# A change to a kernel

A Trainium2 kernel in raw Bass. Each change is traced through the code before it is run; then its result is given, and at the end why.

## The inputs

From the reference program:

~~~python
kernel_name = 'mk_perceiver_d2_seqx_r4_be68a6'
~~~

The reference program's inputs, by name, type and shape:

~~~text
x: float32 [16, 64, 256]
ctx_1024: float32 [16, 1601, 256]
mask_BxS2_bf0: bool [16, 1601]
L0_xattn_Wq: float32 [256, 256]
L0_xattn_bq: float32 [256]
L0_xattn_Wk: float32 [256, 256]
L0_xattn_bk: float32 [256]
L0_xattn_Wv: float32 [256, 256]
L0_xattn_bv: float32 [256]
L0_xattn_Wo: float32 [256, 256]
L0_xattn_bo: float32 [256]
L0_xattn_rel_k: float32 [5, 16]
L0_xattn_rel_v: float32 [5, 16]
L0_attn_W_q: float32 [256, 256]
L0_attn_W_dkv: float32 [256, 64]
L0_attn_W_uk: float32 [64, 256]
L0_attn_W_uv: float32 [64, 256]
L0_attn_W_o: float32 [256, 256]
L0_attn_ln_gamma: float32 [64]
L0_attn_ln_beta: float32 [64]
L0_ffn_router_w: float32 [8, 256]
L0_ffn_router_b: float32 [8]
L0_ffn_w_up: float32 [8, 512, 256]
L0_ffn_w_down: float32 [8, 256, 512]
L0_ffn_shared_w_up: float32 [1, 512, 256]
L0_ffn_shared_w_down: float32 [1, 256, 512]
L1_xattn_Wq: float32 [256, 256]
L1_xattn_bq: float32 [256]
L1_xattn_Wkv: float32 [256, 512]
L1_xattn_bkv: float32 [512]
L1_xattn_Wout: float32 [256, 256]
L1_xattn_bout: float32 [256]
L1_attn_norm_in_w: float32 [256]
L1_attn_conv_w: float32 [256, 1, 4]
L1_attn_conv_b: float32 [256]
L1_attn_q_w: float32 [256, 1024]
L1_attn_k_w: float32 [256, 1024]
L1_attn_v_w: float32 [256, 1024]
L1_attn_out_w: float32 [1024, 256]
L1_attn_alpha_w: float32 [256, 1024]
L1_attn_alpha_b: float32 [1024]
L1_attn_beta_w: float32 [256, 16]
L1_attn_beta_b: float32 [16]
L1_attn_head_norm_w: float32 [16, 64]
L1_attn_u1_w: float32 [256, 64]
L1_attn_u1_b: float32 [64]
L1_attn_u2_w: float32 [64, 256]
L1_attn_u2_b: float32 [256]
L1_attn_ff_norm_w: float32 [256]
L1_attn_ff_w1: float32 [256, 1024]
L1_attn_ff_w3: float32 [256, 1024]
L1_attn_ff_w2: float32 [1024, 256]
L1_ffn_w_gate: float32 [704, 256]
L1_ffn_w_up: float32 [704, 256]
L1_ffn_w_down: float32 [256, 704]
~~~

## The kernel

This version passes the check below. Parts that the changes do not touch are left out, as marked.

~~~python
import numpy as np
import concourse.bass as bass
from concourse import mybir
from contextlib import ExitStack
F32 = mybir.dt.float32
BF16 = mybir.dt.bfloat16
U8 = mybir.dt.uint8
ALU = mybir.AluOpType
ACT = mybir.ActivationFunctionType
AXX = mybir.AxisListType.X
B, S, D = 16, 64, 256
S2 = 1601
H, HD = 16, 16
NT = B * S // 128
KC = D // 128
NCH = -(-S2 // 128)
CHK = [min(128, S2 - 128 * c) for c in range(NCH)]
NKB = -(-S2 // 512)
KBS = [(S2 + n) // NKB for n in range(NKB)][::-1]
KB0 = [sum(KBS[:n]) for n in range(NKB)]
RT = 4
RR = 128 // RT
HPT = RR // HD
NPR = 8 // RT
NEG = -1.0e30
E_MOE, F_MOE = 9, 512
RD = 4
class Bank:
# ... lines 29 to 31 left out
    def use(self, bank):
        self.local[bank] += 1
        return bank, self.local[bank]
    def value(self, bank, local):
        return self.base[bank] + self.stride[bank] * self.step + local
def loop(nc, eng, count):
    return nc.Fori(0, count, engines=bass.OrderedEngineSet([eng.engine]), hint_back_edge=True)
class Persistent:
    def __init__(self, nc, ctx, c):
        def sb(name, shape, dt=F32):
            return ctx.enter_context(nc.sbuf_tensor(name, shape, dt))
# ... lines 43 to 103 left out
def cross_attention(nc, g, n, ctx_t, w, rel=None, mask=None):
    tag = f"x{n}_"
    with nc.cleanup_on_exit(), ExitStack() as ctx:
        def sb(name, shape, dt=F32):
            return ctx.enter_context(nc.sbuf_tensor(tag + name, shape, dt))
        def sem(name):
            return nc.alloc_semaphore(tag + name)
# ... lines 111 to 122 left out
        qT = sb("qT", [128, 2, B * S])
# ... lines 124 to 128 left out
        V = sb("V", [128, 2, H, 32])
        PT = sb("PT", [128, 3, H * S])
        ones = sb("ones", [128, 128], BF16)
        mx = sb("mx", [128, H // 2, NKB])
        nm = sb("nm", [128, RT, RR])
        nmb = sb("nmb", [128, NPR, 128], BF16)
# ... lines 135 to 156 stand in the diff
            mT8 = sb("mT8", [128, B * NCH], U8)
            kbias = sb("kbias", [128, B, NCH])
            kbs = sb("kbs", [128, 2, NCH])
            mrow8 = sb("mrow8", [128, B * S2], U8)
            mb = sb("mb", [128, S2], BF16)
            mfirst = sb("mfirst", [128, 1])
        w_in, ctx_in = sem("w_in"), [[sem(f"ctx_in{p}{k}") for k in range(NKB)] for p in range(2)]
        set_v, set_p, zero_p = sem("set_v"), sem("set_p"), sem("zero_p")
# ... lines 165 to 171 stand in the diff
        dve_passed, pool_passed = sem("dve_passed"), sem("pool_passed")
        tab_done, kbs_done, e_done, rv_done = sem("tab_done"), sem("kbs_done"), sem("e_done"), sem("rv_done")
        ot_out, on_done = sem("ot_out"), sem("on_done")
        bvx_done, bias_full, bias_out = sem("bvx_done"), sem("bias_full"), sem("bias_out")
        PJ, SC, OT = [g.P[0], g.P[5], g.P[6]], g.P[1:1 + RT], g.P[7]
        WS = H * S // RT
        UN = 4 * NKB
        NSET = 4 if rel else 1
        class Schedule:
            def __init__(self, bank, ahead, attend, tail):
                self.D = bank.use(0) if rel and ahead else None
                self.K = [[bank.use(1 + gg) for gg in (0, 1)] for _ in range(NKB)] if ahead else None
                self.NM = bank.use(0) if attend else None
                self.V = [bank.use(0) for _ in range(NCH)] if attend else None
                self.DEN, self.WO = (bank.use(1), bank.use(2)) if tail else (None, None)
# ... lines 187 to 213 left out
        C_DEN, U_DEN = 2, 2
        C_WO, U_WO = 5, 6
        def later(b, k=1):
            return not (isinstance(b, int) and b < k)
        def rows(r):
            return slice(RR * r, RR * r + RR)
        block = ctx.enter_context(nc.Block())
        @block.sync
        def _(sp):
            loads = [(wq[:, :, :, :], w["wq"]), (wk[:, :, :, :], w["wk"]), (wv[:, :, :], w["wv"]),
                     (wo[:, :, :], w["wo"]), (bq[:, :], w["bq"]), (bk[:, :], w["bk"]), (bv[:, :], w["bv"]),
# ... lines 225 to 231 stand in the diff
            if rel:
                loads += [(hmask[:, :], g.c["hmask8"])]
            assert len(loads) == NLOAD, len(loads)
            for dst, src in loads:
                sp.dma_start(dst, src).then_inc(w_in, 16)
# ... lines 237 to 240 left out
            with sp.Fori(0, B // 2 - 1) as i:
                for p in (0, 1):
                    for k in range(NKB):
                        sp.wait_ge(s_full, (2 * i + p) * NCH + -(-(KB0[k] + KBS[k]) // 128))
                        sp.dma_start(cT[:, p, :, KB0[k]:KB0[k] + KBS[k]],
                                     ctx_t[bass.ds(2 * i + p + 2, 1), :, :, KB0[k]:KB0[k] + KBS[k]]
                                     .rearrange("a p c n -> p (a c) n")).then_inc(ctx_in[p][k], 16)
        @block.gpsimd
        def _(pool):
            pool.memset(V[:, :, :, :], 0.0).then_inc(zero_p, 1)
            pool.memset(ones[:, :], 1.0).then_inc(set_p, 1)
            pool.wait_ge(zero_p, 1)
            pool.memset(V[:, :, :, 16:17], 1.0).then_inc(set_p, 1)
            def body(bank, plan, i, p, flags):
                ahead, attend, tail = flags
                b = 2 * i + p
                if ahead:
# ... lines 258 to 273 stand in the diff
                            pool.wait_ge(free[pb], bank.value(pb, use))
                        pool.sem_inc(pool_passed, 1)
                        pool.tensor_copy(kbf[:, :, KB0[k]:KB0[k] + KBS[k]], kT[:, 1 - p, :, KB0[k]:KB0[k] + KBS[k]])\
                            .then_inc(kbf_done, 1)
                if attend and rel:
                    pool.wait_ge(exp_done, NCH * b + 1)
                    if later(b):
                        pool.wait_ge(rv_done, b)
                    for j in range(RD):
                        pool.tensor_tensor(
                            Ej[:, j, :].rearrange("p (h q) -> p h q", h=H),
                            PT[:, 2, :].rearrange("p (h q) -> p h q", h=H),
                            kmask[:, j, None, :].to_broadcast([128, H, S]), ALU.mult).then_inc(e_done, 1)
            pool.wait_ge(set_p, 2)
            pool.wait_ge(w_in, 16 * NLOAD)
            run(pool, body)
        @block.scalar
        def _(act):
            ln_scalar(act, g, n)
            act.wait_ge(w_in, 16 * NLOAD)
            for u in range(4):
                t, gg = divmod(u, 2)
                act.wait_ge(q_full, u + 1)
                act.activation(qT[:, gg, 512 * t:512 * t + 512], g.P[u][:, :], ACT.Identity,
                               bias=bq[:, gg:gg + 1]).then_inc(q_out, 1)
            def body(bank, plan, i, p, flags):
                ahead, attend, tail = flags
                b = 2 * i + p
                if ahead:
                    if later(b):
                        act.wait_ge(s_full, NCH * b)
                        act.wait_ge(kbf_done, NKB * b)
                    for k in range(NKB):
                        for gg in range(2):
                            pb, use = plan.K[k][gg]
                            act.wait_ge(full[pb], bank.value(pb, use))
                            act.activation(kT[:, 1 - p, gg, KB0[k]:KB0[k] + KBS[k]], PJ[pb][:, 0:KBS[k]],
                                           ACT.Identity, bias=bk[:, gg:gg + 1]).then_inc(free[pb], 1)
                    if mask:
                        if attend:
                            act.wait_ge(max_read, UN * (b + 1))
                        act.activation(mb[:, None, :], mrow8[:, None, bass.ds(S2 * (b + 1), S2)], ACT.Copy, scale=mfirst[:, :])\
                           .then_inc(mb_done, 1)
                if attend:
                    if mask:
                        act.wait_ge(kbs_done, b + 1)
                    for c in range(NCH):
                        slot = 2 if c == 0 else c % 2
                        if c == 0:
                            if later(b):
                                act.wait_ge(av_done, NCH * b)
                                if rel:
                                    act.wait_ge(e_done, RD * b)
# ... lines 327 to 329 left out
                        bias = kbs[0:CHK[c], p, c:c + 1] if mask else 0.0
                        act.activation(PT[0:CHK[c], slot, :].rearrange("p (r x) -> p r x", r=RT),
                                       g.PS[0:CHK[c], 1:1 + RT, 0:WS], ACT.Exp,
                                       scale=HD ** -0.5, bias=bias).then_inc(exp_done, 1)
                    if rel:
# ... lines 335 to 337 left out
                    if later(b):
# ... lines 339 to 343 left out
        def _(dve):
            ln_vector(dve, g, n)
            dve.wait_ge(w_in, 16 * NLOAD)
            dve.memset(nm[:, :, :], 0.0).then_inc(set_v, 1)
            if rel:
# ... lines 349 to 351 left out
            if rel:
                dve.tensor_copy(rmaskb[:, :, :], rmask[:, :, :]).then_inc(set_v, 1)
                dve.tensor_tensor(rdk[:, :], relk[:, 0:RD], relk[:, RD:RD + 1].to_broadcast([128, RD]), ALU.subtract)\
                   .then_inc(tab_done, 1)
                dve.tensor_tensor(rdv[:, :, :], relv[:, 0:RD, :], relv[:, RD:RD + 1, :].to_broadcast([128, RD, 32]),
                                  ALU.subtract).then_inc(set_v, 1)
                dve.wait_ge(tab_done, 1)
                dve.tensor_tensor(Rd[:, :, :], rdk[:, :, None].to_broadcast([128, RD, 8]),
                                  hmask[:, None, :].to_broadcast([128, RD, 8]), ALU.mult).then_inc(set_v, 1)
# ... lines 361 to 365 left out
            dve.wait_ge(q_out, 4)
            def body(bank, plan, i, p, flags):
                ahead, attend, tail = flags
                b = 2 * i + p
                if ahead:
                    if later(b):
                        dve.wait_ge(s_full, NCH * b)
                    if mask:
                        if later(b):
                            dve.wait_ge(exp_done, NCH * b)
                        dve.sem_inc(dve_passed, 1)
                        dve.tensor_copy(kbs[:, 1 - p:2 - p, :], kbias[:, bass.ds(b + 1, 1), :]).then_inc(kbs_done, 1)
# ... lines 378 to 389 stand in the diff
                    dve.tensor_copy(qbf[:, :, :, :], qbd[:, 1 - p, :, :, :]).then_inc(qbf_done, 1)
                    if rel:
                        pb, use = plan.D
# ... lines 393 to 400 stand in the diff
                    dve.reciprocal(rec[:, :], PJ[pb][:, 0:4 * S]).then_inc(free[pb], 1)
                    dve.wait_ge(free[pb], bank.value(pb, use))
                    dve.tensor_tensor(oN[:, :, :], oT[:, :, :], rec[:, :].rearrange("p (j q) -> p j q", j=4), ALU.mult)\
                       .then_inc(on_done, 1)
                def add_output():
                    pb, use = plan.WO
                    dve.wait_ge(full[pb], bank.value(pb, use))
                    if not later(b, 2):
                        dve.wait_ge(bias_out, 2)
                    tile = i if p else i - 1
                    x = g.X[64 * (1 - p):64 * (1 - p) + 64, bass.ds(tile, 1), :]
                    dve.tensor_tensor(x, x, PJ[pb][64 * (1 - p):64 * (1 - p) + 64, None, 0:D], ALU.add)\
                       .then_inc(free[pb], 1)
                def maximum(u):
                    kb, k = divmod(u, 4)
                    dve.wait_ge(max_full, UN * (b + 1) + u + 1)
                    dve.reduce_max(mx[:, H0[k]:H0[k] + 3:2, kb], g.PS[:, 5:7, 0:KBS[kb]], AXX).then_inc(max_read, 1)
                if attend:
                    pb, use = plan.NM
                    dve.wait_ge(full[pb], bank.value(pb, use))
                    dve.tensor_tensor(nmb[:, :, :], PJ[pb][:, None, 0:128].to_broadcast([128, NPR, 128]),
                                      pmask[:, :, None].to_broadcast([128, NPR, 128]), ALU.mult).then_inc(free[pb], 1)
                for c in range(NCH) if attend else ():
                    pb, use = plan.V[c]
                    dve.wait_ge(full[pb], bank.value(pb, use))
                    if later(b) or c >= 2:
                        dve.wait_ge(av_done, NCH * b + (c - 1 if c >= 2 else 0))
                    dve.tensor_copy(V[0:CHK[c], c % 2, :, 0:HD],
                                    PJ[pb][0:CHK[c], 0:D].rearrange("p (h d) -> p h d", h=H)).then_inc(free[pb], 1)
# ... lines 430 to 437 left out
                if ahead:
                    for u in range(UN) if not attend else ():
                        maximum(u)
                    dve.wait_ge(max_read, UN * (b + 2))
                    if attend:
                        pb, use = plan.NM
                        dve.wait_ge(full[pb], bank.value(pb, use))
                    dve.tensor_reduce(nm[:, :, 0:NPR], mx[:, :, :].rearrange("p (r j) k -> p r j k", r=RT), AXX, ALU.max,
                                      negate=True).then_inc(nm_done, 1)
                    if not attend:
# ... lines 448 to 453 left out
                if tail and not attend:
# ... lines 455 to 458 left out
        def _(pe):
            ln_tensor(pe, g, n)
            pe.wait_ge(w_in, 16 * NLOAD)
            xnt_ready(pe, g, n)
            for u in range(4):
                t, gg = divmod(u, 2)
                for c in range(KC):
                    last = pe.matmul(g.P[u][:, :], wq[:, c, gg, :], g.XNT[:, c, 512 * t:512 * t + 512],
                                     start=c == 0, stop=c == KC - 1)
                last.then_inc(q_full, 1)
            pe.wait_ge(bvx_done, 2 if rel else 1)
# ... lines 470 to 474 left out
            pe.wait_ge(q_out, 4)
            def body(bank, plan, i, p, flags):
                ahead, attend, tail = flags
                b = 2 * i + p
                def take(where):
                    pb, use = where
                    if not (isinstance(bank.value(pb, use), int) and bank.value(pb, use) <= 1):
                        pe.wait_ge(free[pb], bank.value(pb, use) - 1)
# ... lines 483 to 486 left out
                def maximum(u):
                    kb, k = divmod(u, 4)
                    keys = slice(KB0[kb], KB0[kb] + KBS[kb])
                    if u == 0:
                        pe.wait_ge(qbf_done, b + 2)
                        if rel:
                            pe.wait_ge(dxb_done, 2 * (b + 2))
                        if mask:
                            pe.wait_ge(mb_done, b + 2)
                        for pb, use in plan.K[NKB - 1]:
                            pe.wait_ge(free[pb], bank.value(pb, use))
                    if k == 0:
                        pe.wait_ge(kbf_done, NKB * (b + 1) + kb + 1)
                    if tail and u in (U_DEN, U_WO):
                        pb, use = plan.DEN if u == U_DEN else plan.WO
                        pe.wait_ge(free[pb], bank.value(pb, use))
                    if u:
                        pe.wait_ge(max_read, UN * (b + 1) + u)
                    more = rel and kb == 0
                    for x in (0, 1) if mask else ():
                        r = (H0[k] + 2 * x) // 2
                        pe.matmul(g.P[5 + x][:, 0:KBS[kb]], ones[rows(r), :], mb[rows(r), keys], start=True, stop=False,
                                  skip_group_check=True)
                    for x in (0, 1):
                        r, gg = divmod(H0[k] + 2 * x, 2)
                        last = pe.matmul(g.P[5 + x][:, 0:KBS[kb]], qbf[rows(r), gg, :, :].rearrange("p i q -> p (i q)"),
                                         kbf[rows(r), gg, keys], start=not mask, stop=not more, skip_group_check=True)
                    for jj in (0, 1) if more else ():
                        for x in (0, 1):
                            hp = H0[k] + 2 * x
                            last = pe.matmul(g.P[5 + x][:, 0:128], Dxb[:, jj, 128 * hp:128 * hp + 128], rmaskb[:, jj, :],
                                             start=False, stop=jj == 1, skip_group_check=True)
                    last.then_inc(max_full, 1)
                def denominators():
                    pb = take(plan.DEN)
                    if ahead:
                        pe.wait_ge(max_read, UN * (b + 1) + U_DEN)
                    pe.wait_ge(ot_out, b)
                    pe.matmul(PJ[pb][:, 0:4 * S], selden[:, :], oT[:, :, :].rearrange("p j q -> p (j q)"),
                              start=True, stop=True).then_inc(full[pb], 1)
                def output():
                    pb = take(plan.WO)
                    if ahead:
                        pe.wait_ge(max_read, UN * (b + 1) + U_WO)
                    pe.wait_ge(on_done, b)
                    for j in range(4):
                        last = pe.matmul(PJ[pb][64 * (1 - p):64 * (1 - p) + 64, 0:D], oN[:, j, :], wo[:, j, :],
                                         start=j == 0, stop=j == 3)
                    last.then_inc(full[pb], 1)
                def attend_values(c):
                    pe.wait_ge(exp_done, NCH * b + c + 1)
                    pb, use = plan.V[c]
                    pe.wait_ge(free[pb], bank.value(pb, use))
                    if c == 0 and later(b):
# ... lines 541 to 544 left out
                    for h in range(H):
                        r = 32 * (h % 4)
                        last = pe.matmul(OT[r:r + 32, S * (h // 4):S * (h // 4) + S], V[0:CHK[c], c % 2, h, :],
                                         PT[0:CHK[c], slot, S * h:S * h + S], start=c == 0 and h < 4,
                                         stop=c == NCH - 1 and not rel, skip_group_check=True)
                    last.then_inc(av_done, 1)
                def scores(c):
                    if c or later(b):
                        pe.wait_ge(exp_done, NCH * b + c)
                    more = rel and c == 0
                    for r in range(RT):
                        pe.matmul(SC[r][0:CHK[c], 0:WS], ones[rows(r), 0:CHK[c]],
                                  nmb[rows(r), :, :].rearrange("p j q -> p (j q)"), start=True, stop=False, skip_group_check=True)
                    for gg in (0, 1):
                        for r in range(RT):
                            last = pe.matmul(SC[r][0:CHK[c], HPT * S * gg:HPT * S * gg + HPT * S],
# ... lines 561 to 580 stand in the diff
                    for k in range(NKB):
                        context_in(k, 1)
                        for gg in range(2):
                            pb = take(plan.K[k][gg])
                            for c in range(KC):
                                last = pe.matmul(PJ[pb][:, 0:KBS[k]], wk[:, c, gg, :],
# ... lines 587 to 589 left out
                if attend:
                    pe.wait_ge(nm_done, b + 1)
                    pb = take(plan.NM)
                    for r in range(RT):
                        last = pe.matmul(PJ[pb][rows(r), 0:128], nm[:, r, :], g.ident[:, :], start=True, stop=True)
                    last.then_inc(full[pb], 1)
                    for c in range(NCH):
                        pb = take(plan.V[c])
                        for cc in range(KC):
                            last = pe.matmul(PJ[pb][0:CHK[c], 0:D], cT[:, p, cc, 128 * c:128 * c + CHK[c]],
                                             wv[:, cc, :], start=cc == 0, stop=cc == KC - 1)
                        last.then_inc(full[pb], 1)
                        if ahead and c in EARLY:
                            maximum(EARLY[c])
                        if c == 0:
# ... lines 605 to 611 stand in the diff
                        if ahead and c in LATE:
                            maximum(LATE[c])
                        if tail and c == C_DEN:
                            denominators()
                        if tail and c == C_WO:
                            output()
                    attend_values(NCH - 1)
                    if rel:
                        pe.wait_ge(e_done, RD * (b + 1))
                        for j in range(RD):
                            for r in range(4):
                                ej = Ej[:, j, :].rearrange("p (k r q) -> p r k q", r=4, q=S)[:, r]
                                last = pe.matmul(OT[32 * r:32 * r + 32, 0:4 * S], rdv[:, j, :], ej,
                                                 start=False, stop=j == RD - 1, skip_group_check=True)
                        last.then_inc(rv_done, 1)
                for u in range(UN) if ahead and not attend else ():
                    maximum(u)
                if tail and not attend:
# ... lines 630 to 634 left out
def latent_attention(nc, g, n, w):
    tag = f"l{n}_"
    with nc.cleanup_on_exit(), ExitStack() as ctx:
        def sb(name, shape, dt=F32):
            return ctx.enter_context(nc.sbuf_tensor(tag + name, shape, dt))
        def sem(name):
            return nc.alloc_semaphore(tag + name)
# ... lines 642 to 653 left out
        qT, kT = sb("qT", [128, KC, B * S]), sb("kT", [128, KC, B * S])
# ... lines 655 to 660 left out
        V = sb("V", [128, 2, 8, 32])
# ... lines 662 to 666 left out
        p_full, q_out, lat_out = sem("p_full"), sem("q_out"), sem("lat_out")
# ... lines 668 to 672 left out
        qbd_done, v_done = sem("qbd_done"), sem("v_done")
# ... lines 674 to 698 left out
        def later(b, k=1):
            return not (isinstance(b, int) and b < k)
        block = ctx.enter_context(nc.Block())
        @block.sync
        def _(sp):
            for dst, src in ((wq[:, :, :], w["W_q"]), (wd[:, :, :], w["W_dkv"]), (wuk[:, :], w["W_uk"]),
# ... lines 705 to 707 left out
                sp.dma_start(dst, src).then_inc(w_in, 16)
        @block.gpsimd
        def _(pool):
            pool.wait_ge(w_in, 16 * NL)
            pool.wait_ge(q_out, NT)
# ... lines 713 to 715 left out
            def body(i, p, ahead, attend):
                b = 2 * i + p
                if ahead:
                    if later(b):
                        pool.wait_ge(s_full, b)
                    pool.tensor_tensor(
                        qbd[:, 1 - p, :, :].rearrange("p c (h q) -> p c h q", h=8),
                        qT[:, :, None, bass.ds(S * (b + 1), S)].to_broadcast([128, KC, 8, S]),
                        hmask[:, None, :, None].to_broadcast([128, KC, 8, S]), ALU.mult).then_inc(qbd_done, 1)
                    if later(b):
                        pool.wait_ge(av_full, b)
                    pool.tensor_tensor(V[:, 1 - p, :, :].rearrange("p n (o d) -> p n o d", o=2),
                                       vn[:, bass.ds(b + 1, 1), :].rearrange("p a (n o d) -> p (a n) o d", o=2, d=HD),
# ... lines 729 to 731 left out
        def _(act):
            ln_scalar(act, g, n)
            act.wait_ge(w_in, 16 * NL)
            for t in range(NT):
                act.wait_ge(p_full, t + 1)
                act.activation(qn[:, t, :], g.P[t][:, 0:D], ACT.Copy).then_inc(q_out, 1)
# ... lines 738 to 746 left out
            for k in range(8):
                act.wait_ge(t_full, k + 1)
                dst = qT if k < 4 else kT
                act.activation(dst[:, :, 256 * (k % 4):256 * (k % 4) + 256],
                               g.P[k][:, :].rearrange("p (c n) -> p c n", c=KC), ACT.Copy).then_inc(t_out, 1)
            def body(i, p, ahead, attend):
                b = 2 * i + p
                if attend:
                    act.wait_ge(tr_full, b + 1)
                    if later(b):
# ... lines 757 to 762 left out
                if attend:
                    act.wait_ge(av_full, b + 1)
                    if later(b):
# ... lines 766 to 770 left out
        def _(dve):
            ln_vector(dve, g, n)
            for t in range(NT):
                dve.wait_ge(q_out, t + 1)
# ... lines 775 to 799 left out
            def body(i, p, ahead, attend):
                b = 2 * i + p
                if ahead:
# ... lines 803 to 809 left out
                    dve.reduce_max(m[:, :], x, AXX).then_inc(step, 1)
# ... lines 811 to 813 left out
                    dve.reduce_sum(den[:, :], x, AXX).then_inc(step, 1)
# ... lines 815 to 824 left out
        def _(pe):
# ... lines 826 to 836 left out
            pe.wait_ge(q_out, NT)
# ... lines 838 to 870 left out
            def body(i, p, ahead, attend):
                b = 2 * i + p
                if ahead:
                    pe.wait_ge(qbd_done, b + 2)
# ... lines 875 to 902 left out
NR = 8
FC = F_MOE // 128
def moe(nc, g, n, w):
    tag = f"e{n}_"
    with nc.cleanup_on_exit(), ExitStack() as ctx:
        def sb(name, shape, dt=F32):
            return ctx.enter_context(nc.sbuf_tensor(tag + name, shape, dt))
        def sem(name):
            return nc.alloc_semaphore(tag + name)
# ... lines 912 to 932 left out
        def _(sp):
            for dst, src in ((wr[:, :, :], w["wr"]), (br[:, :], w["br"]), (tri[:, :, :], g.c["tri"])):
                sp.dma_start(dst, src).then_inc(w_in, 16)
            def load(q, e):
                sp.dma_start(wu[:, q, :, :], w["up"][bass.ds(e, 1)].rearrange("a p c n -> p (a c) n")).then_inc(wu_in[q], 16)
                sp.dma_start(wd[:, q, :, :], w["down"][bass.ds(e, 1)].rearrange("a p c n -> p (a c) n")).then_inc(wd_in[q], 16)
# ... lines 939 to 961 left out
        def _(dve):
# ... lines 963 to 968 left out
            dve.reduce_max(m[:, :], pr[:, :, :], AXX).then_inc(acc, 1)
# ... lines 970 to 1062 left out
    link(dve.tensor_reduce(am, src, AXX, ALU.max, apply_absolute_value=True))
# ... lines 1064 to 1080 left out
def fp4_mlp(nc, g, n, w):
    tag = f"f{n}_"
    with nc.cleanup_on_exit(), ExitStack() as ctx:
        def sb(name, shape, dt=F32):
            return ctx.enter_context(nc.sbuf_tensor(tag + name, shape, dt))
        def sem(name):
            return nc.alloc_semaphore(tag + name)
# ... lines 1088 to 1116 left out
        def later(t, k=1):
            return not (isinstance(t, int) and t < k)
# ... lines 1119 to 1168 left out
        def _(dve):
# ... lines 1170 to 1180 left out
            def body(t, ahead):
# ... lines 1182 to 1195 left out
                quantize(dve, step, base + 2, (signs, PIECES + 2 + 2 * t + (1 if ahead else 0)),
                         blocks(h[:, :]), blocks(hq[:, 0:I4]), buf,
                         (lambda: dve.wait_ge(th_full, 2 * t)) if later(t) else None)
# ... lines 1199 to 1269 left out
        self.sem, self.names, self.at = sem, list(names), 0
# ... lines 1271 to 1276 left out
def delta_rule(nc, g, n, w):
    tag = f"d{n}_"
    with nc.cleanup_on_exit(), ExitStack() as ctx:
        def sb(name, shape, dt=F32):
            return ctx.enter_context(nc.sbuf_tensor(tag + name, shape, dt))
        def sem(name):
            return nc.alloc_semaphore(tag + name)
# ... lines 1284 to 1290 left out
        idq = sb("idq", [128, S])
# ... lines 1292 to 1303 left out
        X, XT = XX[:, 0], XX[:, 1]
# ... lines 1305 to 1308 left out
        V = sb("V", [128, 2, HP, DK])
# ... lines 1310 to 1332 left out
        PE = Steps(sem("pe_steps"), ["qT", "kT", "kbT"] + [f"D{f}" for f in F] + [f"M0{f}" for f in F]
# ... lines 1334 to 1338 left out
        AP = Steps(sem("act_pre"), ["q", "k", "qq", "kk", "nrm", "a", "v"])
        AC = Steps(sem("act_steps"), ["qT", "kbT"]
# ... lines 1341 to 1362 left out
        def _(sp):
# ... lines 1364 to 1370 left out
            for dst, src in loads:
                sp.dma_start(dst, src).then_inc(w_in, 16)
# ... lines 1373 to 1375 left out
        def _(pool):
# ... lines 1377 to 1380 left out
            def tile(t, first):
# ... lines 1382 to 1384 left out
                for l in range(LV - 1):
                    m = 1 << l
                    nb = S // (2 * m)
                    for f in F:
                        pool.wait_ge(DV.sem, DV.reached(f"T{l + 1}", t))
# ... lines 1390 to 1490 left out
        def _(dve):
# ... lines 1492 to 1510 left out
            dve.tensor_copy(idqb[:, :], idq[:, :]).then_inc(setup, 1)
# ... lines 1512 to 1621 left out
        def _(pe):
# ... lines 1623 to 1695 left out
            def levels(t, first):
                def after(steps, name):
                    pe.wait_ge(steps.sem, steps.reached(name, t))
                    pe.sem_inc(pe_passed, 1)
# ... lines 1700 to 1730 left out
                for l in range(LV):
                    for f in F:
# ... lines 1733 to 1742 left out
                        PE.mark(heads(g.P[2 + f], lambda r, hp: C[l][r, f, hp, :],
                                      lambda r, hp: idq[r, :] if l == 0 else Y[r, f, hp, :] if l == 1 else X[r, f, hp, :],
                                      start=False, stop=True, skip_group_check=True), f"Y{l}{f}")
# ... lines 1746 to 1789 left out
def gated_mlp(nc, g, n, w):
    tag = f"g{n}_"
    with nc.cleanup_on_exit(), ExitStack() as ctx:
        def sb(name, shape, dt=F32):
            return ctx.enter_context(nc.sbuf_tensor(tag + name, shape, dt))
        def sem(name):
            return nc.alloc_semaphore(tag + name)
# ... lines 1797 to 1809 left out
        def _(sp):
            for dst, src in ((w1[:, :, :], w["w1"]), (w3[:, :, :], w["w3"]), (w2[:, :, :], w["w2"]), (fw[:, :], w["fw"])):
                sp.dma_start(dst, src).then_inc(w_in, 16)
# ... lines 1813 to 1854 left out
        def _(pe):
# ... lines 1856 to 1864 left out
            for th in (0, 1):
                for fc in range(FFC):
                    k = FFC * th + fc
                    for bank, wt, full in ((k % 2, w1, h1_full), (2 + k % 2, w3, h3_full)):
                        if k >= 2:
                            pe.wait_ge(h_out, k - 1)
                        for c in range(KC):
                            last = pe.matmul(g.P[bank], wt[:, c, 128 * fc:128 * fc + 128], g.XNT[:, c, 512 * th:512 * th + 512],
# ... lines 1873 to 1882 left out
def _chunked(w):
    k, m = w.shape
    return np.ascontiguousarray(w.reshape(k // 128, 128, m).transpose(1, 0, 2))
def _tiled(w):
    w = w.reshape(w.shape[:-1] + (RT, 2, HPT, HD))
    return np.ascontiguousarray(np.moveaxis(w, -3, -4).reshape(w.shape[:-4] + (2, 128)))
def _spread(w):
    out = np.zeros((4, 32, 4) + w.shape[1:], w.dtype)
    out[:, 0:HD] = np.moveaxis(w.reshape((4, 4, HD) + w.shape[1:]), 0, 2)
    return out.reshape((128, 4) + w.shape[1:])
def _attention_weights(wq, bq, wk, bk, wv, bv, wo, bo):
    return {
        "wq": _tiled(_chunked(wq)), "wk": _tiled(_chunked(wk)), "wv": _chunked(wv), "wo": _spread(wo),
        "bq": np.ascontiguousarray(_tiled(bq).T), "bk": np.ascontiguousarray(_tiled(bk).T),
        "bv": _spread(bv), "bo": np.tile(bo[None], (128, 1)),
    }
def _constants():
    p = np.arange(128)
    rel = np.clip(p[:, None] - np.arange(S)[None], -2, 2) + 2
# ... lines 1902 to 1907 stand in the diff
        sibling[:, lv] = (p[:, None] % S) >> lv == (i[None] >> lv) - 1
# ... lines 1909 to 1915 stand in the diff
        "causal": np.where(np.arange(S)[None] <= p[:, None] % S, 0.0, NEG),
        "tri": np.tile(np.tril(np.ones((NR, NR)), -1)[None], (128, 1, 1)),
        "eps6": np.full((128, 1), 1e-6), "bones": (p[:, None] // 64 == p[None] // 64) / 64.0,
        "bdm": p[:, None] // 64 == np.arange(2)[None], "dm": idq,
        "cm": -sibling, "cos": np.cos(angles), "sin": np.sin(angles),
    }
    c = {k: np.ascontiguousarray(v).astype(np.float32) for k, v in c.items()}
    return c | {"pm": sibling.astype(bool)}
def _arrays(i):
# ... lines 1925 to 1933 left out
    a["rel_k"] = np.tile(rk.T, (128 // HD, 1))
    relv = np.zeros((128, RD + 1, 32), rv.dtype)
    relv[:, :, 0:HD] = rv[None]
    a["rel_v"] = relv
    v4 = np.zeros((4, 32, 1), rv.dtype)
    v4[:, 0:HD, 0] = rv[None, RD]
# ... lines 1940 to 1945 left out
    a["la_gamma"], a["la_beta"] = (np.tile(i["L0_attn_ln_" + k][None], (128, 1)) for k in ("gamma", "beta"))
    up = np.concatenate([i["L0_ffn_w_up"], i["L0_ffn_shared_w_up"]])
    down = np.concatenate([i["L0_ffn_w_down"], i["L0_ffn_shared_w_down"]])
    a["mo_up"] = up.transpose(0, 2, 1).reshape(E_MOE, KC, 128, F_MOE).transpose(0, 2, 1, 3)
    a["mo_down"] = down.transpose(0, 2, 1).reshape(E_MOE, FC, 128, D).transpose(0, 2, 1, 3)
    a["mo_wr"] = _chunked(i["L0_ffn_router_w"].T)
    a["mo_br"] = np.tile(i["L0_ffn_router_b"][None], (128, 1))
    p5 = {k[8:]: v for k, v in i.items() if k.startswith("L1_attn_")}
    def columns(v):
        return np.moveaxis(v.reshape((KC, 128) + v.shape[1:]), 0, 1)
    a["db_qk"] = np.stack([_chunked(p5["q_w"]), _chunked(p5["k_w"])], 2)
# ... lines 1957 to 1960 left out
    a["db_u2b"], a["db_bb"] = np.tile(p5["u2_b"][None], (128, 1)), np.tile(p5["beta_b"][None], (128, 1))
    a["db_nw"], a["db_cb"], a["db_fw"] = columns(p5["norm_in_w"]), columns(p5["conv_b"]), columns(p5["ff_norm_w"])
    a["db_cw"] = columns(p5["conv_w"][:, 0])
    a["db_ab"], a["db_hnw"] = p5["alpha_b"].reshape(HP, 128).T, p5["head_norm_w"].reshape(HP, 128).T
    gu = np.zeros((2, IC * 128, D), i["L1_ffn_w_gate"].dtype)
    gu[0, :I4], gu[1, :I4] = i["L1_ffn_w_gate"], i["L1_ffn_w_up"]
    a["fp_gu"] = gu.reshape(2 * IC, 128, D).transpose(1, 0, 2)
    a["fp_down"] = np.pad(i["L1_ffn_w_down"], ((0, 0), (0, IP - I4))).reshape(KC, 128, IP).transpose(1, 0, 2)
    m = i["mask_BxS2_bf0"]
    mt = np.zeros((B, NCH * 128), bool)
# ... lines 1971 to 1975 left out
    return {k: np.ascontiguousarray(v) for k, v in a.items()}
def build_program(nc, i, out):
    def group(prefix):
        return {k[len(prefix):]: v for k, v in i.items() if k.startswith(prefix)}
    with ExitStack() as ctx:
        g = Persistent(nc, ctx, group("c_"))
        load_x(nc, g, i["x"])
        cross_attention(nc, g, 0, i["ctx"], group("xa0_"), rel={"k": i["rel_k"], "v": i["rel_v"], "v4": i["rel_v4"]})
        latent_attention(nc, g, 1, group("la_"))
        moe(nc, g, 2, group("mo_"))
        cross_attention(nc, g, 3, i["ctx"], group("xa1_"), mask={"T": i["mask_T"], "row": i["mask_row"]})
# ... lines 1987 to 1990 left out
def kernel(**inputs):
    import concourse.bacc as bacc
    from concourse.bass_utils import run_bass_kernel_spmd
    arrays = _arrays({k: np.asarray(v) for k, v in inputs.items()})
# ... lines 1995 to 1999 left out
    y = np.asarray(r.results[0]["out"])
    return y.transpose(1, 0, 2).reshape(B, S, D)
~~~

## The check

Each version is built for the chip and then run in the instruction-level simulator with its race detector on. The run must end, and the outputs must be finite and agree with the reference within bounds. A version can fail by a data race, a semaphore race, a deadlock, NaN or inf, wrong values, a read of memory that it has not written, or a refusal by the build. The simulator fills memory that was never written with NaN and refuses most reads of bytes that still belong to an earlier tile.

## Change 1, to the kernel above

~~~diff
--- before.py
+++ after.py
@@ -135,22 +135,24 @@
         oT = sb("oT", [128, 4, S])
         rec = sb("rec", [128, 4 * S])
         oN = sb("oN", [128, 4, S])
-        NLOAD = 18 if rel else 14
+        NLOAD = 20 if rel else 14
         if rel:
             hmask = sb("hmask", [128, 8])
             relk = sb("relk", [128, RD + 1])
             rdk = sb("rdk", [128, RD])
             Rd = sb("Rd", [128, RD, 8])
-            qs = sb("qs", [128, 2, S])
             relv = sb("relv", [128, RD + 1, 32])
             rdv = sb("rdv", [128, RD, 32])
             rv4 = sb("rv4", [128, 1])
             rmask = sb("rmask", [128, 2, 128])
             rmaskb = sb("rmaskb", [128, 2, 128], BF16)
             kmask = sb("kmask", [128, RD, S])
-            idq = sb("idq", [128, S])
+            idq = sb("idq", [128, 2, S])
+            idq8 = sb("idq8", [128, 8])
+            selj = sb("selj", [128, RD])
+            Dj = sb("Dj", [128, 2, H, RD])
             Ds = sb("Ds", [128, 2, H])
-            Dx = sb("Dx", [128, 2, 2, H * S])
+            Dx = sb("Dx", [128, 2, 2, H * 8])
             Dxb = sb("Dxb", [128, 2, H * S], BF16)
             Ej = sb("Ej", [128, RD, H * S])
         if mask:
@@ -165,7 +167,7 @@
         full = [sem("proj_full"), sem("pair_full0"), sem("pair_full1")]
         free = [sem("proj_free"), sem("pair_free0"), sem("pair_free1")]
         q_full, q_out = sem("q_full"), sem("q_out")
-        qs_done, qbd_done, qbf_done = sem("qs_done"), sem("qbd_done"), sem("qbf_done")
+        ds_done, qbd_done, qbf_done = sem("ds_done"), sem("qbd_done"), sem("qbf_done")
         dx_done, dxb_done, kbf_done = sem("dx_done"), sem("dxb_done"), sem("kbf_done")
         max_full, max_read, nm_done, mb_done = sem("max_full"), sem("max_read"), sem("nm_done"), sem("mb_done")
         s_full, exp_done, av_done = sem("s_full"), sem("exp_done"), sem("av_done")
@@ -225,7 +227,8 @@
                      (bo[:, :], w["bo"]), (hmt[:, :], g.c["hmt"]), (pmask[:, :], g.c["pmask"]), (selden[:, :], g.c["selden"])]
             if rel:
                 loads += [(relk[:, :], rel["k"]), (relv[:, :, :], rel["v"]), (rv4[:, :], rel["v4"]),
-                          (rmask[:, :, :], g.c["rmask"]), (kmask[:, :, :], g.c["kmask"]), (idq[:, :], g.c["idq"])]
+                          (rmask[:, :, :], g.c["rmask"]), (kmask[:, :, :], g.c["kmask"]), (idq[:, :, :], g.c["idqr"]),
+                          (idq8[:, :], g.c["idq8"]), (selj[:, :], g.c["selj"])]
             if mask:
                 loads += [(mT8[:, :], mask["T"]), (mrow8[:, :], mask["row"].to_broadcast([128, B * S2])),
                           (mfirst[:, :], g.c["mfirst"])]
@@ -258,16 +261,18 @@
                     if attend:
                         pool.wait_ge(max_full, UN * (b + 1))
                     if rel:
-                        pb, use = plan.D
-                        pool.wait_ge(free[pb], bank.value(pb, use))
+                        pool.wait_ge(ds_done, b + 2)
                         if later(b):
                             pool.wait_ge(s_full, NCH * (b - 1) + 1)
+                        pool.tensor_tensor(
+                            Dx[:, 1 - p, :, :].rearrange("p j (h q) -> p (j h) q", h=H),
+                            Ds[:, :, :].rearrange("p j h -> p (j h)")[:, :, None].to_broadcast([128, 2 * H, 8]),
+                            idq8[:, None, :].to_broadcast([128, 2 * H, 8]), ALU.mult).then_inc(dx_done, 1)
                         for jj in (0, 1):
-                            for dst, done in ((Dx[:, 1 - p, jj, :], dx_done), (Dxb[:, jj, :], dxb_done)):
-                                pool.tensor_tensor(
-                                    dst.rearrange("p (h q) -> p h q", h=H),
-                                    Ds[:, jj, :, None].to_broadcast([128, H, S]),
-                                    idq[:, None, :].to_broadcast([128, H, S]), ALU.mult).then_inc(done, 1)
+                            pool.tensor_tensor(
+                                Dxb[:, jj, :].rearrange("p (h q) -> p h q", h=H),
+                                Ds[:, jj, :, None].to_broadcast([128, H, S]),
+                                idq[:, jj, None, :].to_broadcast([128, H, S]), ALU.mult).then_inc(dxb_done, 1)
                     for k in range(NKB):
                         for gg in (0, 1):
                             pb, use = plan.K[k][gg]
@@ -378,12 +383,6 @@
                     dve.tensor_tensor(qbd[:, 1 - p, :, :, :],
                                       qT[:, :, None, bass.ds(S * (b + 1), S)].to_broadcast([128, 2, HPT, S]),
                                       hmt[:, None, :, None].to_broadcast([128, 2, HPT, S]), ALU.mult).then_inc(qbd_done, 1)
-                    if rel:
-                        if attend:
-                            pb, use = plan.D
-                            dve.wait_ge(max_full, UN * (b + 1))
-                        dve.sem_inc(dve_passed, 1)
-                        dve.tensor_copy(qs[:, :, :], qT[:, :, bass.ds(S * (b + 1), S)]).then_inc(qs_done, 1)
                     dve.wait_ge(qbd_done, b + 2)
                     if attend:
                         dve.wait_ge(max_full, UN * (b + 1))
@@ -393,8 +392,11 @@
                         dve.wait_ge(full[pb], bank.value(pb, use))
                         if attend:
                             dve.wait_ge(dxb_done, 2 * (b + 1))
-                        dve.tensor_copy(Ds[:, :, :], PJ[pb][:, 0:2 * H].rearrange("p (j h) -> p j h", j=2))\
-                           .then_inc(free[pb], 1)
+                        dve.tensor_tensor(Dj[:, :, :, :].rearrange("p a h j -> p a j h"),
+                                          PJ[pb][:, 0:2 * RD * H].rearrange("p (a j h) -> p a j h", a=2, j=RD),
+                                          selj[:, None, :, None].to_broadcast([128, 2, RD, H]), ALU.mult).then_inc(free[pb], 1)
+                        dve.wait_ge(free[pb], bank.value(pb, use))
+                        dve.reduce_sum(Ds[:, :, :], Dj[:, :, :, :], AXX).then_inc(ds_done, 1)
                 def denominators():
                     pb, use = plan.DEN
                     dve.wait_ge(full[pb], bank.value(pb, use))
@@ -561,20 +563,24 @@
                                              kT[rows(r), p, gg, 128 * c:128 * c + CHK[c]],
                                              qbd[rows(r), p, gg, :, :].rearrange("p i q -> p (i q)"),
                                              start=False, stop=not more, skip_group_check=True)
-                    for jj in (0, 1) if more else ():
-                        for r in range(RT):
-                            last = pe.matmul(SC[r][0:CHK[c], 0:WS], rmask[:, jj, :], Dx[:, p, jj, WS * r:WS * r + WS],
-                                             start=False, stop=jj == 1, skip_group_check=True)
+                    for n8 in range(2 * RT) if more else ():
+                        jj, turn = divmod(n8, RT)
+                        for t in range(RT):
+                            r = (t + turn) % RT
+                            out = SC[r][:, 0:WS].rearrange("p (h a t q) -> p h a t q", h=4, a=2, t=4)[:, :, jj, t]
+                            last = pe.matmul(out, rmask[rows(t), jj, :], Dx[rows(t), p, jj, 32 * r:32 * r + 32]
+                                             .rearrange("p (h q) -> p h q", h=4), start=False, stop=n8 == 2 * RT - 1,
+                                             skip_group_check=True)
                     last.then_inc(s_full, 1)
                 if ahead:
                     if rel:
                         pb = take(plan.D)
-                        pe.wait_ge(qs_done, b + 2)
-                        for jp in (0, 1):
+                        for jj in (0, 1):
                             for gg in range(2):
-                                out = PJ[pb][64 * jp:64 * jp + 64, 0:2 * H].rearrange("p (j r g i) -> p g j r i", j=2, r=RT, g=2)
-                                last = pe.matmul(out[:, gg], qs[:, gg, :],
-                                                 Rd[:, jp:RD:2, :].rearrange("p j (r i) -> p j r i", r=RT), start=True, stop=True)
+                                out = PJ[pb][:, RD * H * jj:RD * H * jj + RD * H].rearrange("p (j r g i) -> p g j r i", j=RD, r=RT, g=2)
+                                q = qT[:, gg, S * (b + 1) + 32 * jj:S * (b + 1) + 32 * jj + 32].rearrange("p (t q) -> p t q", t=4)
+                                last = pe.matmul(out[:, gg], q[:, :, None, :].to_broadcast([128, 4, RD, 8]),
+                                                 Rd[:, :, :].rearrange("p j (r i) -> p j r i", r=RT), start=True, stop=True)
                         last.then_inc(full[pb], 1)
                     if attend:
                         pe.wait_ge(max_read, UN * (b + 1))
@@ -605,7 +611,7 @@
                             pb, use = plan.NM
                             pe.wait_ge(free[pb], bank.value(pb, use))
                             if rel:
-                                pe.wait_ge(dx_done, 2 * (b + 1))
+                                pe.wait_ge(dx_done, b + 1)
                         scores(c)
                         if c:
                             attend_values(c - 1)
@@ -1902,6 +1908,8 @@
     half = np.arange(HR, dtype=np.float32) / np.float32(HR)
     angles = (p[:, None] % S).astype(np.float32) * (np.float32(1) / np.float32(10000) ** half)[None]
     idq = p[:, None] % S == np.arange(S)[None]
+    row_j, row_q = p // 8 % RD, np.stack([32 * jj + p // 32 * 8 + p % 8 for jj in (0, 1)], 1)
+    row_rel = np.clip(p[None, None] - row_q[:, :, None], -2, 2) + 2
     sibling = np.zeros((128, LV, S // 2))
     for lv in range(LV):
         i = np.arange(S).reshape(-1, 2, 1 << lv)[:, 1].reshape(-1)
@@ -1909,7 +1917,8 @@
     c = {
         "ident": np.eye(128), "hmt": p[:, None] % RR // HD == np.arange(HPT)[None], "pmask": p[:, None] % RR == np.arange(NPR)[None], "mfirst": np.where(p[:, None] % RR == 0, NEG, 0.0),
         "selden": p[:, None] == 32 * (p[None] // 32) + HD,
-        "rmask": np.stack([np.concatenate([(rel == 2 * jj + jp).T for jp in (0, 1)], 0) for jj in (0, 1)], 1),
+        "rmask": row_rel == row_j[:, None, None], "idqr": row_q[:, :, None] == np.arange(S)[None, None],
+        "idq8": p[:, None] % 8 == np.arange(8)[None], "selj": row_j[:, None] == np.arange(RD)[None],
         "kmask": np.stack([rel == j for j in range(RD)], 1),
         "idq": idq,
         "hmask8": p[:, None] // HD == np.arange(8)[None],
~~~

### Trace

1. The diff in order.
 - Buffers: `NLOAD` 20 under `rel`. `qs` is gone. `idq` becomes [128,2,64]. New are `idq8`, `selj` and `Dj` [128,2,16,4]. `Dx` shrinks to [128,2,2,128].
 - Semaphores: `qs_done` is replaced by `ds_done`.
 - Loads: `idqr`, `idq8`, `selj`.
 - Pool: waits on `ds_done`, writes `Dx` in one instruction and `Dxb` in two.
 - Vector: the `qs` copy goes, with its `max_full` wait, `dve_passed` increment and `qs_done` increment. The D evacuation becomes a masked product and a sum.
 - Tensor, scores: K=32 matmuls from `rows(t)` into `SC[r]`.
 - Tensor, D: reads `qT` directly, and the `qs_done` wait goes.
 - Tensor: the `dx_done` wait becomes b+1.
 - Constants: `rmask`, `idqr`, `idq8`, `selj`.

2. Load count. Before, `rel` added 6+1 loads to 11, giving 18. Now it adds 8+1, giving 20, and mask stays at 11+3=14. The assert holds. `Dx` falls from 16 KiB to 2 KiB per partition and the additions are under 1 KiB, so space is no issue.

3. Do the row indices agree? In the D matmul the stationary columns run (t, j, q) with sizes 4, 4, 8, so output row p = 32t+8j+q holds query 32jj+8t+q. The constants give `row_j = p // 8 % RD` and `row_q = 32*jj + p//32*8 + p%8`, the same rule. Row 45 is t=1, j=1, q=5, hence query 13 for jj=0 on both sides. Output columns are 64jj+16j+head with head = 4r+2g+i, and `Rd` supplies j, (r i). Shapes are [128,4,4,2] on both sides. The values match.

4. Vector evacuation. `PJ[pb][:, 0:128]` viewed as (a j h) is multiplied by `selj` into `Dj` viewed as a j h. One PSUM input, one SBUF input, three free dimensions, all fp32: legal. `reduce_sum` over j leaves the column with j = `row_j`. The read after write on this engine is held by `dve.wait_ge(free[pb], bank.value(pb, use))`, a count that the product itself completes; the printed bank 0 users are all evacuated by Vector.

5. Could `Dj` or `Ds` be overwritten too early? At b=0 `dve.wait_ge(dxb_done, 2 * (b + 1))` asks for 2, both `Dxb` writes of batch 0, which ran after Pool waited `ds_done` ≥ 1. So the earlier sum and Pool's `Dxb` reads are over. Pool's earlier `Dx` instruction reads the same partitions on the same cores, each of which finishes its share first. At b=7 the wait is 16, from eight batches of two.

6. Pool. The prologue b=-1 waits `ds_done` ≥ 1, b=0 waits 2, b=14 waits 16; one increment per batch fits. `Dx[:,1-p]` viewed (j h) q is [128,32,8], equal to both broadcasts. Its old reader is batch b-1's first scores, held by `s_full ≥ NCH*(b-1)+1`. `Dxb` is held by `max_full`. `dx_done` now counts one per batch and Tensor waits b+1. These close.

7. Score columns. `SC[r]` has 256 columns, (h a t q) = 4·2·4·8. Picking jj and t leaves [128,4,8]; the right operand is `Dx[rows(t),p,jj,32r:32r+32]`, heads 4r to 4r+3. Turns 0 to 3 pair every t with every r for each jj, so the sum is complete. The `nmb` matmul with `start=True` set the bits over all 256 columns, so later ones add.

8. Do the new matmuls mix row tiles in one bank? Turn 0: row tile 0 to `SC[0]`, 1 to `SC[1]`, 2 to `SC[2]`, 3 to `SC[3]`. Turn 1 opens with row tile 0 to `SC[1]`, three instructions after row tile 1 wrote `SC[1]`, with no wait between. The Trainium skill on PSUM states that different row tiles cannot access one bank at the same time and that software must synchronise them; on TensorE it states that matmuls of different row groups run concurrently, a few ns apart. Turn 1's first matmul needs only row tile 0 to be free, and row tile 1 started slightly later, so an overlap in bank and quadrants is possible. The rotation separates the four matmuls inside a turn, not the turn boundaries. The printed score and maximum code keeps one row tile per bank between waits, so this is new exposure. Whether the checker models two Tensor writes so is not shown.

9. What did the removed `qs_done` wait carry? Tensor's D matmul reads `Rd` and `qT`. `qT` comes from Scalar and is covered by `pe.wait_ge(q_out, 4)`. `Rd` is written by Vector with `.then_inc(set_v, 1)`, late in setup and after `tab_done`. Formerly `pe.wait_ge(qs_done, b + 2)` waited for a Vector instruction issued after that setup. Now the first D at b=-1 has `take(plan.D)`, whose value is 1 at the first use if the base starts at 0, hence no wait, and nothing else inside the body. `q_out` and `w_in` say nothing about Vector.

10. Could another printed line order `Rd`? `pe.wait_ge(bvx_done, 2 if rel else 1)` waits on an increment whose site is left out, and lines 470 to 474 are left out too; a `set_v` wait there would close it. Vector's lines 361 to 365 are also hidden. No printed Tensor line waits on `set_v`. Pool's printed style is to wait for its own setup (`pool.wait_ge(set_p, 2)`) and let later increments carry it; if Vector does likewise, the removed wait was the only carrier, and Tensor reads `Rd` unordered with its write.

11. The `qT` operand uses `S * (b + 1) + 32 * jj:...+32`, where the neighbouring accesses use `bass.ds`. Plain slices are a documented form, so a refusal is only a lesser risk. The stationary pattern has three free dimensions, one of step 0, and the count is 128 columns. Legal as far as the skill states.

12. The dropped `dve_passed` increment has no printed waiter, and the following `qbf` copy still has `qbd_done` and `max_full` before it. No cycle appears: D needs `qT`, Vector needs D, Pool needs `ds_done`, Tensor scores need `dx_done`.

13. Weighing. Arithmetic, counts and slot reuse hold. Two ordering gaps remain: `Rd` in the prologue, met first unless a hidden wait covers it, and row tiles sharing `SC` banks at turn boundaries. Both are unordered accesses to one memory. The forecast is a data race, with a pass possible if the left-out lines wait on `set_v` and the row-tile overlap goes unflagged.

Verdict before the run: it fails with a data race (chance of passing: 40 in 100).

### Result

The version was refused by the build.

~~~text
AssertionError: matmul: the stationary operand (lhsT) lowers to [[2048, 128], [8, 4], [0, 4], [1, 8]], which must be a [K, M] pattern with exactly one free dimension (got 4 dims including the partition dim); slice or rearrange lhsT so its free dims merge (the compiler back end: "RHS AP can only have one free dimension")
  line 460, in cross_attention: @block.tensor
  line 638, in _: run(pe, body)
  line 200, in run: body(Bank(base), plans[0], -1, 1, kinds[0])
  line 582, in body: last = pe.matmul(out[:, gg], q[:, :, None, :].to_broadcast([128, 4, RD, 8]),
~~~

## Trying a fix

The message refuses the stationary operand of Tensor's D matmul in `cross_attention`, first built for the prologue body with b = -1. Its pattern `[[2048, 128], [8, 4], [0, 4], [1, 8]]` is the 128 partitions of `qT`, then t by step 8, the repeat over `RD` by step 0, and q by step 1. These free dimensions cannot merge, and lhsT takes exactly one. Change 1 set this off by deleting `qs` and broadcasting `qT` directly, which step 11 of the trace called legal. A repair can lay out columns 32t+8j+q contiguously for each `gg` and `jj`. Slicing lhsT cannot remove the repeat, so Vector writes a widened `qs` and Tensor waits for it. That wait also carries the order for `Rd`, missed in step 9. The other printed stationary operands have one free dimension or merge into one.

~~~diff
--- before.py
+++ after.py
@@ -142,4 +142,5 @@
             rdk = sb("rdk", [128, RD])
             Rd = sb("Rd", [128, RD, 8])
+            qs = sb("qs", [128, 2, 4 * S])
             relv = sb("relv", [128, RD + 1, 32])
             rdv = sb("rdv", [128, RD, 32])
@@ -169,4 +170,5 @@
         q_full, q_out = sem("q_full"), sem("q_out")
         ds_done, qbd_done, qbf_done = sem("ds_done"), sem("qbd_done"), sem("qbf_done")
+        qs_done = sem("qs_done")
         dx_done, dxb_done, kbf_done = sem("dx_done"), sem("dxb_done"), sem("kbf_done")
         max_full, max_read, nm_done, mb_done = sem("max_full"), sem("max_read"), sem("nm_done"), sem("mb_done")
@@ -384,4 +386,12 @@
                                       qT[:, :, None, bass.ds(S * (b + 1), S)].to_broadcast([128, 2, HPT, S]),
                                       hmt[:, None, :, None].to_broadcast([128, 2, HPT, S]), ALU.mult).then_inc(qbd_done, 1)
+                    if rel:
+                        if attend:
+                            dve.wait_ge(max_full, UN * (b + 1))
+                        dve.sem_inc(dve_passed, 1)
+                        for gg in range(2):
+                            dve.tensor_copy(qs[:, gg, :].rearrange("p (a j q) -> p a j q", a=8, j=RD),
+                                            qT[:, gg, bass.ds(S * (b + 1), S)].rearrange("p (a q) -> p a q", a=8)[:, :, None, :]
+                                            .to_broadcast([128, 8, RD, 8])).then_inc(qs_done, 1)
                     dve.wait_ge(qbd_done, b + 2)
                     if attend:
@@ -576,9 +586,9 @@
                     if rel:
                         pb = take(plan.D)
+                        pe.wait_ge(qs_done, 2 * (b + 2))
                         for jj in (0, 1):
                             for gg in range(2):
                                 out = PJ[pb][:, RD * H * jj:RD * H * jj + RD * H].rearrange("p (j r g i) -> p g j r i", j=RD, r=RT, g=2)
-                                q = qT[:, gg, S * (b + 1) + 32 * jj:S * (b + 1) + 32 * jj + 32].rearrange("p (t q) -> p t q", t=4)
-                                last = pe.matmul(out[:, gg], q[:, :, None, :].to_broadcast([128, 4, RD, 8]),
+                                last = pe.matmul(out[:, gg], qs[:, gg, 128 * jj:128 * jj + 128],
                                                  Rd[:, :, :].rearrange("p j (r i) -> p j r i", r=RT), start=True, stop=True)
                         last.then_inc(full[pb], 1)
~~~

Each lhsT is now 128 contiguous columns, and slot 128jj+32t+8j+q holds query 32jj+8t+q. Two copies per batch give 2 at b=-1 and match `2 * (b + 2)`. Vector's previous wait on `full[pb]` and the restored `max_full` wait protect `qs` from overwriting. `qs` takes 2 KiB of the 14 KiB that `Dx` freed. Risks are one more semaphore, the dynamic slice's rearrangement, and the row tiles sharing `SC` banks from step 8, which the refusal may have hidden. Chance of passing: 70 in 100.

The patched version failed with a data race.

~~~text
PsumBankConflict: PSUM bank conflict (core 0): PE WRITE(banks) and the earlier PE WRITE(banks) both use PSUM bank 2, partitions 0-31, and nothing orders them: the earlier instruction is PE instruction #136 and engine PE is only synchronized with PE instructions through #120. PSUM collision: two Tensor Engine matmuls from different row tiles (stationary operands at SBUF partitions 32 and 0, tiling mode 32x128) write the same PSUM bank quadrant (partitions 0-127 and 0-127) without ordering. The PE array runs different row tiles of one tiling mode concurrently; on trn2 this is NRT error 1004 (PSUM_COLLISION) at 4 or more fp32 columns per matmul and silently wrong sums at 1-2 columns. Order the two with a semaphore wait, or put them on different banks. (neuron-cc's scheduler fences such pairs, in a pass concourse does not run; Tile serializes the accesses to each PSUM bank.)
[cut]
~~~

### A second try, on top of the first

The run shows the first cause gone, since the program now builds; the fault from step 8 of the trace, which the refusal hid, shows next. The message names two matmuls in bank 2, which is `SC[1]`, with stationary operands at partitions 32 and 0. It is cut before any code line. Row tile 1 writes `SC[1]` in the `nmb` and `kT` matmuls and in turn 0; turn 1 opens with `rows(0)` into `SC[1]`. The earlier write is instruction #136, while the known completion reaches only #120. Change 1's rotation keeps banks distinct inside a turn, but nothing orders one turn after another. A repair can make each new turn wait for the previous one. Since r = (t + turn) % RT does not depend on jj, each bank keeps one row tile within a turn, so both jj can share a turn, which leaves three boundaries instead of seven.

~~~diff
--- before.py
+++ after.py
@@ -170,5 +170,5 @@
         q_full, q_out = sem("q_full"), sem("q_out")
         ds_done, qbd_done, qbf_done = sem("ds_done"), sem("qbd_done"), sem("qbf_done")
-        qs_done = sem("qs_done")
+        qs_done, turn_done = sem("qs_done"), sem("turn_done")
         dx_done, dxb_done, kbf_done = sem("dx_done"), sem("dxb_done"), sem("kbf_done")
         max_full, max_read, nm_done, mb_done = sem("max_full"), sem("max_read"), sem("nm_done"), sem("mb_done")
@@ -575,5 +575,7 @@
                                              start=False, stop=not more, skip_group_check=True)
                     for n8 in range(2 * RT) if more else ():
-                        jj, turn = divmod(n8, RT)
+                        turn, jj = divmod(n8, 2)
+                        if turn and jj == 0:
+                            pe.wait_ge(turn_done, (RT - 1) * b + turn)
                         for t in range(RT):
                             r = (t + turn) % RT
@@ -582,4 +584,6 @@
                                              .rearrange("p (h q) -> p h q", h=4), start=False, stop=n8 == 2 * RT - 1,
                                              skip_group_check=True)
+                        if jj == 1 and turn < RT - 1:
+                            last.then_inc(turn_done, 1)
                     last.then_inc(s_full, 1)
                 if ahead:
~~~

Three increments per batch match the waits `(RT - 1) * b + turn`. Matmuls complete in order, so the last one of a turn stands for all before it. Turn 0 keeps the row tile that wrote each bank before, and the next scores wait on `exp_done`. All pairs of t, r and jj still occur once. Tensor waits only on its own issued work, so no cycle arises. The risks are one more semaphore and numeric faults that the conflict hid. Chance of passing: 82 in 100.

The patched version passed the check.

The run confirms both repairs together: one free dimension in `qs`, and `turn_done` ordering the row tiles. It does not test either hunk alone, whether `Rd` would be ordered without the `qs_done` wait, or a chip, where the patched version was not run. The patch cures both faults. It gives up the direct read of `qT` and the overlap across turns. The restored `max_full` wait before the copies is likely more than `qs` needs, since Vector's earlier wait on `full[pb]` already covers the last reader.

## Why change 1 failed

The rule that decides the refusal is the builder's own, stated in the message: a stationary operand is a [K, M] pattern with exactly one free dimension. Before the change, `qs[:, gg, :]`, a plain copied run of 64 columns, kept to it.

The refusal hid a second fault. The rule there, in the Trainium skill on PSUM, is that different row tiles may not access one bank at the same time, and software must keep them apart. Before the change, each `SC[r]` took matmuls from `rows(r)` and then K=128 ones with `rmask[:, jj, :]`, which span every row tile.

On a chip. The build refuses this version, so no program exists and nothing reaches a chip.

The trace in hindsight. Step 11 went wrong. It wrote out the very pattern, "three free dimensions, one of step 0, and the count is 128 columns", and closed with "Legal as far as the skill states". That closes on the absence of a rule. Every other printed stationary operand, such as `wq[:, c, gg, :]`, `Dxb[:, jj, 128 * hp:128 * hp + 128]`, or `qbf` flattened with `"p i q -> p (i q)"`, merges to one free dimension, while a right operand such as `ej` keeps two; that contrast pointed at a limit on the stationary side. Step 3 checked the shapes and values but not this.

Step 8 holds. Once the first try let the program build, the run reported the overlap of row tiles that this step had found, and so answered its open question: the checker does model two Tensor writes so. The verdict named the right kind of fault for what lay behind the refusal, but the build came first.

The gap over `Rd` in steps 9 and 10 stays untested. In the patched version Tensor waits on `qs_done`, which Vector increments after its setup, so no run shows whether a left-out line covered `Rd` without that wait.

To carry over. When a change feeds a matmul's stationary operand from a broadcast or rearranged view, write out its [step, count] pairs and check that the free dims merge into one; a step of 0 between two real dims prevents it, though the same view may pass as a right operand. When it rotates row tiles over PSUM banks, look for a wait or an explicit drain at each turn boundary, not only for distinct banks inside a turn.
